# A change to a kernel

A Trainium2 kernel in raw Bass. Each change is traced through the code before it is run; then its result is given, and at the end why.

## The kernel

This version passes the check below. Parts that the changes do not touch are left out, as marked.

~~~python
import math
from contextlib import ExitStack
import concourse.bass as bass
from concourse import mybir
F32 = mybir.dt.float32
BF16 = mybir.dt.bfloat16
PART = mybir.dt.float32r
I32 = mybir.dt.int32
ALU = mybir.AluOpType
ACT = mybir.ActivationFunctionType
AX = mybir.AxisListType
P = 128
B, T, D = 2, 1024, 256
N = B * T
C = D // P
W = 512
NCH = N // W
CPB = T // W
DI, DS, DC, DR = 512, 64, 4, 64
CI = DI // P
PAIR = 2
DB = P // PAIR
G, NB = DS // PAIR, DI // DB
QT = W // P
# ... lines 25 to 27 left out
TAPS = 3
# ... lines 29 to 38 left out
        self.sem, self.base = sem, 0
    def at(self, k):
        return self.base + k
# ... lines 42 to 45 left out
        self.nc, self.ctx, self.signals, self.names = nc, ctx, {}, 0
    def sb(self, name, shape, dt=F32, ctx=None):
        self.names += 1
        return (ctx or self.ctx).enter_context(self.nc.sbuf_tensor(f"{name}_{self.names}", shape, dt))
# ... lines 50 to 53 left out
def spread(ap, k):
    p, n = ap.shape
    return ap.rearrange("p (a n) -> p a n", a=1).broadcast_to([p, k, n])
# ... lines 57 to 68 left out
def norm(k, src, dst, centre=True, eps=EPS, weight=None, bias=None, loads=(), later=(), later_in=None, fills=(),
         tiles=(), beside=(), out=None, arrives=None, then=None):
    nc, ps = k.nc, k.ps
# ... lines 72 to 78 left out
    with ExitStack() as ctx:
# ... lines 80 to 108 left out
        def _(pe):
# ... lines 110 to 156 left out
            for n, t in enumerate(tiles):
# ... lines 158 to 172 left out
                if t.after:
                    pe.wait_ge(went_by.sem, went_by.at(t.after))
# ... lines 175 to 238 left out
        def _(act):
# ... lines 240 to 243 left out
            def root(c):
# ... lines 245 to 319 left out
    nc, ps = k.nc, k.ps
# ... lines 321 to 437 left out
class Gathered:
# ... lines 439 to 443 left out
    def fetch(self, pool):
        per = W // P
# ... lines 446 to 468 left out
class Projected:
# ... lines 470 to 475 left out
    def turn(self, pe, c):
        for m in range(C):
            prods = self.products(c, m)
# ... lines 479 to 489 left out
class Tile:
    def __init__(self, products, engine, take, rows=P, cols=W, copies=(), chunk=None, after=0, needs=None,
                 completes=None):
        self.products, self.engine, self.take, self.rows, self.cols = products, engine, take, rows, cols
        self.copies, self.chunk, self.after, self.needs, self.completes = copies, chunk, after, needs, completes
# ... lines 495 to 507 left out
def take_tiles(eng, name, k, tiles, beside=()):
    summed, taken, went_by = k.sig("summed"), k.sig("taken_" + name), k.sig("went_by")
    own, went = 0, 0
    for n, t in enumerate(tiles):
# ... lines 512 to 514 left out
        if t.after:
            eng.wait_ge(went_by.sem, went_by.at(t.after))
# ... lines 517 to 525 left out
class Pending:
    def __init__(self, fetch, invert, normalise, late, tiles, needs, attended, pairs, fetches, by_dma):
        self.invert, self.late = invert, late
        self.fetch, self.normalise, self.tiles, self.needs = fetch, normalise, tiles, needs
        self.attended, self.pairs, self.fetches, self.by_dma = attended, pairs, fetches, by_dma
def project(k, tiles, banks=8, pending=None, beside=()):
    nc, ps = k.nc, k.ps
    own = len(tiles)
    if pending:
        tiles = tiles + pending.tiles
# ... lines 536 to 540 left out
    for t in tiles:
        done[t.engine] += 1
        count.append(done[t.engine])
# ... lines 544 to 546 left out
    with nc.Block() as block:
        @block.tensor
        def _(pe):
            for n, t in enumerate(tiles):
                if t.after:
                    pe.wait_ge(went_by.sem, went_by.at(t.after))
# ... lines 553 to 563 left out
        def take_all(eng, name):
            for n, t in enumerate(tiles):
                if pending and base and name == "dve":
                    if n == 0:
                        pending.normalise(eng, until=pending.by_dma)
                    if n == len(tiles) - banks:
                        pending.normalise(eng, since=pending.by_dma)
# ... lines 571 to 597 left out
    followed.passed(sum(len(t.copies) for t in tiles))
    for name in taken:
        taken[name].passed(done[name])
    if pending:
        k.sig("fetched").passed(0 if base else 32)
# ... lines 603 to 607 left out
def copy_to(dst, func=ACT.Copy, scale=1.0):
    return lambda eng, bank: eng.activation(dst, bank, func, scale=scale)
def dve_copy_to(dst):
# ... lines 611 to 631 left out
def opening(k, a, XN, rms_w, loads):
    nc, ps, X = k.nc, k.ps, k.X
# ... lines 634 to 649 left out
    with ExitStack() as ctx:
# ... lines 651 to 703 left out
        def _(act):
# ... lines 705 to 707 left out
            def root(c):
# ... lines 709 to 730 left out
            root(0)
            square(2)
            root(1)
            square(3)
            square_again(0)
            root(2)
            root_again(0)
            root(3)
# ... lines 739 to 745 left out
        def _(dve):
            def centre(c):
                dve.wait_ge(mean_ready.sem, mean_ready.at(c + 1))
                dve.tensor_tensor(chunk(XN, c), chunk(X, c), spread(ps[:, c, :], C), ALU.subtract)\
# ... lines 750 to 758 left out
            def scale(c):
                dve.wait_ge(rstd_ready.sem, rstd_ready.at(c + 1))
                dve.tensor_tensor(chunk(XN, c), chunk(XN, c), spread(rstd[:, c, :], C), ALU.mult)\
# ... lines 762 to 782 left out
            for f, (root, _) in enumerate(LOG1P_PAIRS):
                dve.memset(k.roots[:, f:f + 1], root).then_inc(set_up.sem, 1)
# ... lines 785 to 787 left out
            dve.tensor_copy(k.ident16[:], k.ident[:]).then_inc(cast.sem, 1)
            dve.tensor_copy(k.late_key[:], masks[:, 0, :]).then_inc(cast.sem, 1)
# ... lines 790 to 805 left out
        def _(pool):
            for c in range(BY_POOL):
                pool.wait_ge(rstd_ready.sem, rstd_ready.at(c + 1))
                pool.tensor_tensor(chunk(XN, c), chunk(XN, c), spread(rstd[:, c, :], C), ALU.mult)\
# ... lines 810 to 827 left out
def mamba(k, a, zs, w_out):
    X = k.X
    with ExitStack() as ctx:
        room = [k.sb(n, [P, QT, NB, PAIR, DB], ctx=ctx) for n in ("dbu_even", "dbu_odd")]
        flat = [r[:, :, :, :, :].rearrange("p a b c d -> p (a b c d)") for r in room]
        XN = flat[0].rearrange("p (c n) -> p c n", c=C)
# ... lines 834 to 839 left out
        for b in range(B):
            with ExitStack() as bctx:
                mamba_batch(k, b, a, room, flat, w, zs, w_out, vec, A, diag, bctx)
def scan_weights(a, flat):
    sizes = (C * 2 * DI, CI * (DR + 2 * DS), DI)
    at = [sum(sizes[:n]) for n in range(4)]
# ... lines 846 to 849 left out
def mamba_batch(k, b, a, room, flat, w, zs, w_out, vec, A, diag, ctx):
# ... lines 851 to 857 left out
    with ExitStack() as c2:
        scan_inputs(k, b, flat, xn, w, vec, A, diag, zs, (zs, w_out) if b else None, du_t, b_t, near, room[0], c2)
    reload = []
    if b + 1 < B:
        reload = scan_weights(a, flat[1])[1]
        reload.append((flat[0][:, 0:C * T].rearrange("p (c n) -> p c n", c=C), k.xn_rows))
    with ExitStack() as c2:
        scan(k, b, A, room, du_t, b_t, near, diag, zs, reload, c2)
def out_products(zs, w_out, h, m):
    return [(w_out[:, c, m * P:(m + 1) * P], zs[:, c, h * W:(h + 1) * W]) for c in range(CI)]
def scan_inputs(k, b, flat, xn, w, vec, A, diag, zs, earlier, du_t, b_t, near, first_dbu, ctx):
    nc, ps = k.nc, k.ps
# ... lines 870 to 875 left out
    whole = k.sb("c_whole", [DS, T], ctx=ctx)
    poly = k.sb("sp_poly", [P, CI, W], ctx=ctx)
    PAIRS, ROOM = len(LOG1P_PAIRS), 3
# ... lines 879 to 887 left out
    SOFT = PAIRS + 3
# ... lines 889 to 896 left out
    def by_dve(tile):
# ... lines 898 to 904 left out
    takes_dve = [t for t in order if by_dve(t)]
# ... lines 906 to 908 left out
    def log_factors(dve, h, which):
        e, n = e_[:, h], h * SOFT
        for f in which:
            b = LOG1P_PAIRS[f][1]
            dve.wait_ge(squared.sem, squared.at(h * PAIRS + f + 1))
            if f:
                dve.wait_ge(soft.sem, soft.at(n + f))
            dve.scalar_tensor_tensor(poly[:], square[:, (h * PAIRS + f) % ROOM], b, poly[:] if f else e,
                                     ALU.add, ALU.mult).then_inc(soft.sem, 1)
    def log_sum(dve, h):
        x, e, n = delta[:, :, h * W:(h + 1) * W], e_[:, h], h * SOFT
        dve.wait_ge(soft.sem, soft.at(n + PAIRS))
        dve.scalar_tensor_tensor(poly[:], e, LOG1P_REAL, poly[:], ALU.add, ALU.mult).then_inc(soft.sem, 1)
        dve.wait_ge(soft.sem, soft.at(n + PAIRS + 1))
        dve.wait_ge(taken.sem, taken.at(take_no["delta", h, CI - 1]))
        dve.scalar_tensor_tensor(x, poly[:], LOG1P_LEAD, x, ALU.mult, ALU.add).then_inc(soft.sem, 1)
    def times_u(dve, h):
        cols, n = slice(h * W, (h + 1) * W), h * SOFT
        x = delta[:, :, cols]
        dve.wait_ge(soft.sem, soft.at(n + PAIRS + 2))
        dve.wait_ge(u_stored.sem, u_stored.at(16 * (h + 1)))
        dve.tensor_tensor(u[:, :, cols], x, u[:, :, cols], ALU.mult).then_inc(soft.sem, 1)
    with nc.Block() as block:
        @block.tensor
        def _(pe):
            if b:
                pe.wait_ge(again.sem, again.at(16 * 4))
            for n, (kind, h, m) in enumerate(order):
                if n >= 8:
                    old = order[n - 8]
                    sem = taken_dve if by_dve(old) else taken
# ... lines 940 to 971 left out
        def _(act):
# ... lines 973 to 1000 left out
            def squares(h, which):
                for f in which:
                    n = h * PAIRS + f
                    if n >= ROOM:
                        old_h, old_f = divmod(n - ROOM, PAIRS)
# ... lines 1006 to 1063 left out
        def _(dve):
# ... lines 1065 to 1080 left out
            def take_c(h):
                take(("C", h, 0), whole[:, h * W:(h + 1) * W], rows=DS)
# ... lines 1083 to 1096 left out
            log_factors(dve, 1, range(PAIRS))
# ... lines 1098 to 1113 left out
        def _(sp):
# ... lines 1115 to 1122 left out
            def store_c(h):
                cols = slice(h * W, (h + 1) * W)
                sp.wait_ge(taken_dve.sem, taken_dve.at(take_no["C", h, 0]))
                sp.dma_start(k.c_rows[b][:, cols], whole[:, cols]).then_inc(c_stored.sem, 16)
            def store_delta(h):
                cols = slice(h * W, (h + 1) * W)
                sp.wait_ge(soft.sem, soft.at(h * SOFT + PAIRS + 2))
# ... lines 1130 to 1153 left out
    squared.passed(CPB * PAIRS)
# ... lines 1155 to 1170 left out
def scan(k, b, A, room, du_t, b_t, near, diag, zs, reload, ctx):
    nc, ps = k.nc, k.ps
# ... lines 1173 to 1176 left out
    MADE_AT = [sum(1 for n in range(SLICES) if max(0, n - 1) <= b) for b in range(NB)]
# ... lines 1178 to 1191 left out
    def count(signal, q, i, per, n):
        return i * per + signal.at(q * LOOPS * per + n)
    def at(i, n):
        return slice(i + n, i + n + 1) if isinstance(i, int) else bass.ds(i + n, 1)
# ... lines 1196 to 1201 left out
    def product(q, i, g, n, t):
# ... lines 1203 to 1207 left out
        return (room[(g + 1) % 2][:, t, :, n, :], du_t[:, chunk, :].rearrange("p (b d) -> p b d", d=DB),
                b_t[:, chunk, at(i * (GB * PAIR), (g + 1) * PAIR + n)])
    with nc.Block() as block:
# ... lines 1211 to 1237 left out
        def _(pool):
            def body(q, i):
                for quad in range(QUADS):
# ... lines 1241 to 1249 left out
                    pool.tensor_tensor(x, x, spread(c_bc[:, g, :], 4), ALU.mult).then_inc(weighed.sem, 1)
# ... lines 1251 to 1299 left out
        def _(pe):
            pe.sem_inc(turned.sem, 1)
            pe.sem_inc(summed.sem, RING)
            def skip(q):
# ... lines 1304 to 1306 left out
                for c in range(CI):
                    mm = pe.matmul(ps[:, ACC + c, :], diag[:, c, :], hs[:, U_SLOT, c, :], start=True, stop=False,
                                   skip_group_check=True)
                mm.then_inc(skipped.sem, 1)
            def turn(q, i, s):
# ... lines 1312 to 1315 left out
                for t in range(QT):
                    mm = pe.transpose(ps[:, DBU + s % RING, t * P:(t + 1) * P],
                                      room[g % 2][:, t, blk, :, :].rearrange("p n d -> p (n d)"), k.ident[:])
                mm.then_inc(turned.sem, 1)
            def sums(q, i, quad):
                pe.wait_ge(weighed.sem, count(weighed, q, i, QUADS, quad + 1))
                for j in range(4):
                    lo = j % 2 * DB
                    mm = pe.matmul(ps[lo:lo + DB, ACC + quad % 2 * 2 + j // 2, :], k.sel2[:, :],
                                   hs[:, quad % RING, j, :], start=False, stop=False, skip_group_check=True)
# ... lines 1326 to 1354 left out
class Job:
    def __init__(self, q, kk, v, out):
        self.q, self.kk, self.v, self.out, self.masked = q, kk, v, out, False
def attention(k, jobs, nk, causal, recip, root, lag, wo, ctx, beside=(), by_pe=0):
    nc, ps = k.nc, k.ps
    KT = (nk + P - 1) // P
    GROUPS = H // 4
    OSB = 4
    krows = min(P, nk)
    for job in jobs:
        if not job.masked:
            job.qx = k.sb("qx", [P, 2, C, T], ctx=ctx)
            job.kx = k.sb("kx", [P, 2, C, nk], ctx=ctx)
# ... lines 1368 to 1370 left out
    pick = k.sb("pick", [P, 2, 2, P], ctx=ctx) if by_pe else None
# ... lines 1372 to 1377 left out
    stored = [k.sig(f"o_stored{n}") for n in range(OSB)]
    fetched, attended, went_by = k.sig("fetched"), k.sig("attended"), k.sig("went_by")
    SLOTS = recip.shape[1]
    fetched_pool = [k.sig(f"fetched_pool{n}") for n in range(SLOTS)]
    PAIRS = len(jobs) * CPB * C
    places = [(e, qc, c) for e in range(len(jobs)) for qc in range(CPB) for c in range(C)]
    by_dma = PAIRS - by_pe
    by_pool = by_dma if by_pe else PAIRS - 1
    picks_made, picked = k.sig("picks_made"), k.sig("picked")
    def fetch_sums(queue, here, pair):
        e, qc, c = places[pair]
        cols = slice(qc * W, (qc + 1) * W)
        parts = k.o_rows[e, c, :, :, cols].rearrange("(j w) r t -> w j r t", w=2)
        queue.dma_start(jobs[e].q[:, c, cols], parts[0]).then_inc(here.sem, 16)
        queue.dma_start(recip[:, pair % SLOTS, :], parts[1]).then_inc(here.sem, 16)
    def normalise(dve, pair):
# ... lines 1394 to 1398 left out
        else:
            dve.wait_ge(fetched.sem, fetched.at(32))
# ... lines 1401 to 1403 left out
    steps_of, ends = [], []
    for job in jobs:
        for qc in range(CPB):
            tiles = range(min(KT, (qc + 1) * W // P) if causal else KT)
            for group in range(GROUPS):
                for t in tiles:
                    steps_of.append((job, qc, group, t, max(0, t * P - qc * W) if causal else 0, t == 0,
                                     t == tiles[-1]))
                ends.append(len(steps_of))
# ... lines 1413 to 1419 stand in the diff
        @block.tensor
        def _(pe):
            def scores(s):
                job, qc, group, t, first, _, _ = steps_of[s]
                diag = causal and t * P >= qc * W
                c, par = divmod(group, 2)
                if s == second:
                    pe.wait_ge(max_in.sem, max_in.at(16 * H // 4))
                if s:
                    pe.wait_ge(weighed.sem, weighed.at(2 * s - 1))
                for j in range(4):
                    m = 2 * s + j // 2
                    rows = slice(32 * j, 32 * j + 32)
                    mm = pe.matmul(ps[0:krows, 2 * (m % 3) + j % 2, first:W], job.kx[rows, par, c, t * P:t * P + krows],
                                   job.qx[rows, par, c, qc * W + first:(qc + 1) * W], start=True, stop=True)
                    if not diag:
                        mm.then_inc(score.sem, 1)
                for j in range(4 if diag else 0):
                    m = 2 * s + j // 2
                    mm = pe.matmul(ps[:, 2 * (m % 3) + j % 2, first:first + P], k.ident16[:], k.early_query[:],
                                   start=False, stop=True, skip_group_check=True)
                    mm.then_inc(score.sem, 1)
            def sums(s):
                job, qc, group, t, first, opens, closes = steps_of[s]
                n = ends.index(next(e for e in ends if e > s))
# ... lines 1445 to 1449 left out
                for j in range(4):
                    mm = pe.matmul(ps[32 * j:32 * j + 32, 6 + n % 2, first:W], job.vh[:, group, j, t, :],
                                   prob[:, (2 * s + j // 2) % 4, j % 2, first:W],
                                   start=opens, stop=closes, skip_group_check=True)
# ... lines 1454 to 1463 left out
            if by_pe:
                pe.wait_ge(picks_made.sem, picks_made.at(6))
            for pair in range(by_dma, PAIRS):
                for par in range(2):
                    n = 2 * pair + par
                    pe.wait_ge(copied.sem, copied.at(n + 1))
                    for w in (1, 0):
                        pe.matmul(ps[:, 2 * (pair - by_dma) + w, :], pick[:, w, par, :], osb[:, n % OSB, :],
                                  start=(par == 0), stop=(par == 1)).then_inc(picked.sem, 1)
        @block.scalar
        def _(act):
# ... lines 1475 to 1481 left out
            if by_pe:
                act.activation(root[:, 0, 0:1], k.eps[:, 0:1], ACT.Abs_reciprocal_sqrt)
        @block.vector
        def _(dve):
# ... lines 1486 to 1489 left out
            if by_pe:
# ... lines 1491 to 1493 left out
                for w, par, rows_of in ((0, 1, even), (1, 0, odd)):
                    for half in range(2):
                        dve.tensor_scalar(by_halves(pick[:, w, par, :])[:, :, half, :], ident[:, :, 1 - half, :],
                                          rows_of, None, ALU.mult).then_inc(picks_made.sem, 1)
            for n in range(NG):
                dve.wait_ge(used.sem, used.at(ends[n]))
                if n >= OSB:
                    dve.wait_ge(stored[n % OSB].sem, stored[n % OSB].at(16 * (n // OSB)))
                dve.tensor_copy(osb[:, n % OSB, :], ps[:, 6 + n % 2, :]).then_inc(copied.sem, 1)
                for step in range(2 * n, min(2 * n + 2, len(beside))):
# ... lines 1504 to 1510 stand in the diff
            for pair in range(by_pool):
                for n in (2 * pair, 2 * pair + 1):
                    pool.wait_ge(stored[n % OSB].sem, stored[n % OSB].at(16 * (n // OSB + 1)))
                if pair >= SLOTS:
                    pool.wait_ge(attended.sem, attended.at(2 * (pair - SLOTS + 1)))
                fetch_sums(pool, fetched_pool[pair % SLOTS], pair)
        @block.sync
        def _(sp):
            sp.wait_ge(rows_copied.sem, rows_copied.at(1))
            later.put_rows(sp, 1)
            for n in range(2 * by_dma):
                sp.wait_ge(copied.sem, copied.at(n + 1))
                c, par = divmod(n % GROUPS, 2)
# ... lines 1524 to 1532 stand in the diff
    score.passed(4 * NS)
    weighed.passed(2 * NS)
    used.passed(NS)
    copied.passed(NG)
    went_by.passed(len(beside))
    for n, s in enumerate(stored):
        s.passed(16 * len(range(n, 2 * by_dma, OSB)))
    picks_made.passed(6 if by_pe else 0)
    picked.passed(4 * by_pe)
    late = range(in_time[-1] + 1 if in_time else 0, PAIRS)
    inverted, refined = k.sig("inverted"), k.sig("refined")
    def wait_fetched(eng, pair):
# ... lines 1545 to 1547 left out
        else:
            eng.wait_ge(fetched.sem, fetched.at(32))
    def invert_late(act):
        for n, pair in enumerate(late):
            if pair < by_dma:
                wait_fetched(act, pair)
                total = recip[:, pair % SLOTS, :]
            else:
                total = ps[:, 2 * (pair - by_dma) + 1, :]
            act.activation(root[:, n, :], total, ACT.Abs_reciprocal_sqrt).then_inc(inverted.sem, 1)
            act.wait_ge(inverted.sem, inverted.at(2 * n + 1))
            act.activation(root[:, n, :], root[:, n, :], ACT.Square).then_inc(inverted.sem, 1)
    def normalise_late(dve, until=PAIRS, since=0):
        for n, pair in enumerate(late):
# ... lines 1562 to 1564 left out
            x, total, inverse = jobs[e].q[:, c, qc * W:(qc + 1) * W], recip[:, pair % SLOTS, :], root[:, n, :]
            unscaled, sums_in = x, total
            if pair < by_dma:
                wait_fetched(dve, pair)
            else:
                unscaled, sums_in = [ps[:, 2 * (pair - by_dma) + w, :] for w in range(2)]
            dve.wait_ge(inverted.sem, inverted.at(2 * n + 2))
            dve.tensor_tensor(total, sums_in, inverse, ALU.mult).then_inc(refined.sem, 1)
            dve.wait_ge(refined.sem, refined.at(2 * n + 1))
            dve.scalar_tensor_tensor(inverse, total, 2.0, inverse, ALU.subtract, ALU.mult).then_inc(refined.sem, 1)
            dve.wait_ge(refined.sem, refined.at(2 * n + 2))
            dve.scalar_tensor_tensor(x, unscaled, -1.0, inverse, ALU.mult, ALU.mult).then_inc(attended.sem, 2)
    tiles, needs = [], []
    for e, job in enumerate(jobs):
        for h in range(CPB):
            for m in range(C):
                prods = [(wo[:, c, m * P:(m + 1) * P], job.q[:, c, h * W:(h + 1) * W]) for c in range(C)]
# ... lines 1582 to 1588 stand in the diff
    def __init__(self, k, jobs, negmax, rows, max_in):
        self.k, self.jobs, self.negmax, self.rows, self.max_in = k, jobs, negmax, rows, max_in
        self.tiles = T // P
        self.part = len(jobs) * self.tiles // 2
        self.banks = self.part // 4
    def turn(self, pe, part, bank):
        for n in range(self.part):
            at = part * self.part + n
# ... lines 1597 to 1600 left out
        at = slice(part * self.part * P, (part + 1) * self.part * P)
        return dve.tensor_copy(self.rows[:].rearrange("p e t -> p (e t)")[:, at],
                               self.k.ps[0:H, bank:bank + self.banks, :].rearrange("p a b -> p (a b)"))
    def put_rows(self, sp, part):
        e, first = part * self.part // self.tiles, part * self.part % self.tiles * P
        cols = slice(first, first + self.part * P)
        for group in range(H // 4):
            c, par = divmod(group, 2)
            spare = 16 * (1 - par)
            sp.dma_start(self.jobs[e].qx[spare:P:32, par, c, cols], self.rows[4 * group:4 * group + 4, e, cols])\
              .then_inc(self.max_in[part].sem, 16)
def maxima(k, jobs, nk, causal, prob, negmax, later, ctx):
    nc, ps = k.nc, k.ps
    TILES = T // P
    STRIPS = 4
    masked_act, masked_dve, v_spread = k.sig("masked_act"), k.sig("masked_dve"), k.sig("v_spread")
    scored, maxed, turned, joined = k.sig("scored"), k.sig("maxed"), k.sig("turned"), k.sig("max_joined")
# ... lines 1618 to 1621 left out
    to_mask = [job for job in jobs if not job.masked]
    fills = []
    for e in range(NJ):
        for t in range(TILES):
            n = (t + 1) * P if causal else nk
            for o in range(0, n, W):
                m = min(W, n - o)
                per = 4 if m <= W // 4 else 2 if m <= W // 2 else 1
                for g in range(0, 4, per):
                    fills.append((e, t, o, m, W // per, range(g, g + per), causal and o + m == n))
    PART = NJ * TILES // 2
# ... lines 1633 to 1639 stand in the diff
        @block.scalar
        def _(act):
            for job in to_mask:
                act.activation(job.qx[:, 0], job.q, ACT.Copy, scale=k.heads[:, 0:1]).then_inc(masked_act.sem, 1)
                act.activation(job.kx[:, 0], job.kk, ACT.Identity, scale=k.heads[:, 2:3],
                               bias=k.heads[:, 4:5]).then_inc(masked_act.sem, 1)
        @block.gpsimd
        def _(pool):
# ... lines 1648 to 1650 left out
            for e, job in enumerate(jobs):
                pool.memset(job.vh[:], 1.0).then_inc(v_spread.sem, 1)
                pool.wait_ge(v_spread.sem, v_spread.at(5 * e + 1))
                for group in range(H // 4):
                    c, par = divmod(group, 2)
                    pool.tensor_copy(job.vh[:, group, :, :, 0:DK],
                                     job.v[:].rearrange("p t (c j r d) -> p c r j t d", c=C, j=4, r=2)[:, c, par])\
# ... lines 1658 to 1662 left out
        def _(pe):
            for f, fill in enumerate(fills):
                if fill is None:
                    pe.wait_ge(maxed.sem, maxed.at(f - 1))
                    later.turn(pe, 0, STRIPS * (f % 2)).then_inc(turned.sem, 1)
                    continue
                e, t, o, m, room, groups, masked = fill
                qx, kx = jobs[e].qx, jobs[e].kx
                if to_mask and (t, o, groups[0]) == (0, 0, 0):
                    pe.wait_ge(masked_act.sem, masked_act.at(2 * e + 2))
                    pe.wait_ge(masked_dve.sem, masked_dve.at(2 * e + 2))
                if f >= 2:
                    pe.wait_ge(maxed.sem, maxed.at(f - 1))
                for n, group in enumerate(groups):
                    c, par = divmod(group, 2)
                    at = n * room
                    for j in range(STRIPS):
                        strip = slice(32 * j, 32 * j + 32)
                        mm = pe.matmul(ps[:, STRIPS * (f % 2) + j, at:at + m], qx[strip, par, c, t * P:(t + 1) * P],
# ... lines 1682 to 1690 stand in the diff
                dve.tensor_scalar(job.qx[:, 1], job.q, k.heads[:, 1:2], None, ALU.mult).then_inc(masked_dve.sem, 1)
                dve.tensor_scalar(job.kx[:, 1], job.kk, k.heads[:, 3:4], k.heads[:, 5:6], ALU.mult, ALU.add)\
                   .then_inc(masked_dve.sem, 1)
            for f, fill in enumerate(fills):
                if fill is None:
                    dve.wait_ge(turned.sem, turned.at(1))
                    later.copy(dve, 0, STRIPS * (f % 2)).then_inc(maxed.sem, 1)
                    continue
                e, t, o, m, room, groups, _ = fill
                per = len(groups)
                banks = ps[:, STRIPS * (f % 2):STRIPS * (f % 2) + STRIPS, 0:per * room]\
                    .rearrange("p j (g n) -> p j g n", g=per)
                to = (far if o else negmax)[:, e, t, :].rearrange("p (g j) -> p j g", j=STRIPS)
                dve.wait_ge(scored.sem, scored.at(scores_to[f]))
                dve.tensor_reduce(to[:, :, groups[0]:groups[0] + per], banks[:, :, :, 0:m], AX.X, ALU.max,
                                  negate=True).then_inc(maxed.sem, 1)
            if WIDE:
                dve.wait_ge(maxed.sem, maxed.at(NF))
# ... lines 1709 to 1719 left out
    scored.passed(scores_to[-1])
    maxed.passed(NF)
# ... lines 1722 to 1726 left out
def cross(k, a, zs, w_out):
    X = k.X
    with ExitStack() as ctx:
        XN = k.sb("XN", [P, C, N], ctx=ctx)
# ... lines 1731 to 1733 left out
        root = k.sb("recip_root", [P, 4, W], ctx=ctx)
        jobs, tiles = [], []
        for b in range(B):
# ... lines 1737 to 1740 left out
            job.kx = k.sb("kx", [P, 2, C, S2], ctx=ctx)
            job.masked = True
            jobs.append(job)
# ... lines 1744 to 1748 left out
        def keys(job, m):
            def take(dve, bank):
                dve.tensor_scalar(job.kx[:, 0, m, :], bank, k.heads[:, 2:3], k.heads[:, 4:5], ALU.mult, ALU.add)
                return dve.tensor_scalar(job.kx[:, 1, m, :], bank, k.heads[:, 3:4], k.heads[:, 5:6], ALU.mult, ALU.add)
            return take
        steps(k, "chain", [("dve", lambda e, job=job: e.memset(job.v[:], 0.0)) for job in jobs])
        for b, job in enumerate(jobs):
            for h in range(CPB):
                for m in range(C):
                    prods = [(w[0][:, c, m * P:(m + 1) * P], XN[:, c, b * T + h * W:b * T + (h + 1) * W])
                             for c in range(C)]
                    tiles.append(Tile(prods, "act", queries(job, m, slice(h * W, (h + 1) * W)), chunk=b * CPB + h))
        for b, job in enumerate(jobs):
            for m in range(C):
                prods = [(w[1][:, c, m * P:(m + 1) * P], cx[:, c, b * S2:(b + 1) * S2]) for c in range(C)]
                tiles.append(Tile(prods, "dve", keys(job, m), cols=S2))
            prods = [(cx[:, c, b * S2:(b + 1) * S2], w[2][:, c, :]) for c in range(C)]
            tiles.append(Tile(prods, "dve", dve_copy_to(job.v[0:S2, 0, :]), rows=S2, cols=D))
        norm(k, X, XN, loads=[(cx[:], a["ctx"])] + [(t[:], a["cross_" + n]) for t, n in zip(w, "qkvo")], tiles=tiles,
             arrives=Projected(k, tuple(range(NCH - CPB, NCH)), lambda c, m: out_products(zs, w_out, c - (NCH - CPB), m)))
        pending = attention(k, jobs, S2, False, recip, root, 9, w[3], ctx, by_pe=2)
        project(k, [], pending=pending)
def decoder(k, a, out):
    X = k.X
    with ExitStack() as ctx:
        H2 = k.sb("H2", [P, C, N], ctx=ctx)
        vec = k.sb("ffn_vec", [P, C, 4 + TAPS], ctx=ctx)
        with ExitStack() as c1:
            HN = k.sb("HN", [P, C, N], ctx=c1)
            w = k.sb("w_attn", [P, C, 3 * D], ctx=c1)
            swap = k.sb("swap", [P, P], ctx=c1)
            wo = k.sb("w_proj", [P, C, D], ctx=c1)
            rope = k.sb("rope", [P, 2, T], ctx=c1)
            norm_twice(k, X, H2, HN, vec[:, :, 0], vec[:, :, 1],
                       [(vec[:], a["ffn_vec"]), (w[:], a["ffn_attn"]), (wo[:], a["ffn_proj"]), (rope[:], a["rope"]),
# ... lines 1784 to 1790 stand in the diff
                with ExitStack() as c2:
                    pending = causal_batch(k, b, HN, hc, H2, vec, w, wo, swap, rope, qs[b], recip, root, pending, c2)
            project(k, [], pending=pending)
        room = [k.sb(n, [P, size], ctx=ctx)[:, :]
                for n, size in (("hn_then_ff", C * N), ("rows_then_linear", C * N + N // P))]
        w1, w2 = room[0][:, 0:C * FF], room[0][:, C * FF:C * FF + FF // P * D]
        sizes = (C * 3 * D, C * D, C, P)
        at = [sum(sizes[:n]) for n in range(len(sizes) + 1)]
        w, wo, bias, same = [room[1][:, at[n]:at[n + 1]] for n in range(len(sizes))]
        w, wo = w.rearrange("p (c n) -> p c n", c=C), wo.rearrange("p (c n) -> p c n", c=C)
        experts(k, a, H2, vec, room[0].rearrange("p (c n) -> p c n", c=C), room[1].rearrange("p (t d) -> p t d", d=D + 1),
# ... lines 1802 to 1806 left out
        feed_forward(k, a, t1, t2, room[0].rearrange("p (f n) -> p f n", n=W), out)
def taps(HN, hc, vec, b):
    ops = []
    for h in range(CPB):
        lo, hi = h * W, (h + 1) * W
        for c in range(C):
            x, y = HN[:, c, b * T:(b + 1) * T], hc[b][:, c, :]
            ops.append(lambda e, c=c, x=x, y=y, lo=lo, hi=hi: e.tensor_scalar(
                y[:, lo:hi], x[:, lo:hi], vec[:, c, 6:7], None, ALU.mult))
            for d in (1, 2):
                ops.append(lambda e, c=c, x=x, y=y, d=d, lo=max(lo, d), hi=hi: e.scalar_tensor_tensor(
                    y[:, lo:hi], x[:, lo - d:hi - d], vec[:, c, 6 - d:7 - d], y[:, lo:hi], ALU.mult, ALU.add))
    return ops
def causal_batch(k, b, HN, hcs, H2, vec, w, wo, swap, rope, q, recip, root, pending, ctx):
# ... lines 1821 to 1824 left out
    job.kx = k.sb("kx", [P, 2, C, T], ctx=ctx)
    job.masked = True
    hc = hcs[b]
    PER_HALF = C * TAPS
    with ExitStack() as c2:
# ... lines 1830 to 1835 left out
        def query(x, m, cols, par):
            return lambda e: e.activation(job.qx[:, par, m, cols], x, ACT.Copy, scale=k.heads[:, par:par + 1])
        def key(x, m, cols, par):
            return lambda e: e.activation(job.kx[:, par, m, cols], x, ACT.Identity, scale=k.heads[:, 2 + par:3 + par],
                                          bias=k.heads[:, 4 + par:5 + par])
        tiles = []
        for h in range(CPB):
            cols = slice(h * W, (h + 1) * W)
            first = len(tiles)
            for n, dst in enumerate((q, kk)):
                for m in range(C):
# ... lines 1847 to 1860 stand in the diff
def experts(k, a, H2, vec, HN, rows, late):
    nc, ps, X = k.nc, k.ps, k.X
    FT = FF // P
    TT = N // P
    NT = TT + E_ - 1
    with ExitStack() as ctx:
        wv = k.sb("w_wv", [P, E_ * C * 2 * FF], ctx=ctx)
        wp = k.sb("w_down", [P, E_ * FT * D], ctx=ctx)
        wr = k.sb("w_router", [P, C, E_], ctx=ctx)
        before = k.sb("before", [P, P], ctx=ctx)
# ... lines 1871 to 1887 left out
    nc, ps = k.nc, k.ps
# ... lines 1889 to 1992 left out
class Beat:
    def __init__(self, i, c):
        self.i, self.c = i, c
    def times(self, per, extra=0):
        return per * self.c + extra if self.i is None else self.i * (2 * per) + (per * self.c + extra)
    def wait(self, eng, signal, per, extra):
        if self.i is not None or per * self.c + extra > 0:
            eng.wait_ge(signal.sem, self.times(per, signal.base + extra))
    def next(self, n=1):
        return Beat(self.i, self.c + n)
def run_tiles(k, wv, wp, rows, slot, slot_f, places, expert, weights_in, NT, late, ctx):
    nc, ps = k.nc, k.ps
# ... lines 2005 to 2035 left out
    with nc.Block() as block:
# ... lines 2037 to 2077 left out
        def _(pe):
# ... lines 2079 to 2107 left out
            def down_half(tile, h, e):
# ... lines 2109 to 2111 left out
                for f in range(HT):
                    mm = pe.matmul(ps[:, OUT, 0:D], hid_t[:, h, f, :],
                                   wp[:, bass.ds(e * (FT * D) + (h * HT + f) * D, D)],
                                   start=(h == 0 and f == 0), stop=(h == 1 and f == HT - 1), skip_group_check=True)
# ... lines 2116 to 2119 left out
            def body(tile, p, before, now, after):
                opens = tile.i is None and tile.c == 0
                if after is not None and not opens:
# ... lines 2123 to 2127 left out
                if after is not None and not opens:
                    gate_value(tile.next(), 1 - p, 0, after)
                down_half(tile, 0, now)
                turn_hidden(tile, 1)
                if opens:
                    turn_x(tile.next(), 1 - p)
                    gate_value(tile.next(), 1 - p, 0, after)
# ... lines 2135 to 2208 left out
def linear(k, w, wo, bias, same, w1, w2, t1, t2, space):
    nc, ps, X = k.nc, k.ps, k.X
    with ExitStack() as ctx:
        XN = k.sb("XN", [P, C, N], ctx=ctx)
# ... lines 2213 to 2216 left out
        tiles = []
        for h in range(NCH):
            for t in range(h * W // P, (h + 1) * W // P):
                x = [XN[:, c, t * P:(t + 1) * P] for c in range(C)]
                tiles.append(Tile([(x[c], w[:, c, D:2 * D]) for c in range(C)], "act",
                                  copy_to(kt[:, t, :], ACT.Relu), cols=D, chunk=h))
                tiles.append(Tile([(x[c], w[:, c, 2 * D:3 * D]) for c in range(C)], "dve",
                                  lambda e, bank, t=t: e.tensor_copy(
                                      vt[:, t, :, 0:P], bank.rearrange("p (c n) -> p c n", c=C)), cols=D, chunk=h))
            for m in range(C):
                prods = [(w[:, c, m * P:(m + 1) * P], XN[:, c, h * W:(h + 1) * W]) for c in range(C)]
                tiles.append(Tile(prods, "act", copy_to(q[:, m, h * W:(h + 1) * W], ACT.Relu), chunk=h))
# ... lines 2229 to 2231 left out
        tiles.insert(SCALE, Tile([(k.inv[:], s[:])], "dve", lambda e, bank: e.tensor_scalar(
            r[:], bank, D / (D * FF), 1e-8, ALU.mult, ALU.max), cols=2, after=2))
# ... lines 2234 to 2238 left out
        norm(k, X, XN, fills=[(vt[:, :, :, P:P + 1], 1.0)], tiles=tiles, beside=beside,
# ... lines 2240 to 2247 left out
        tiles = []
        for b in range(B):
            for c in range(C):
                tok = range(b * T // P, (b + 1) * T // P)
                tiles.append(Tile([(kt[:, t, c * P:(c + 1) * P], vt[:, t, c, :]) for t in tok], "dve", by_head(b, c),
                                  cols=P + 1))
        project(k, tiles)
        r0 = k.sb("root", [P, 2, W], ctx=ctx)
        r0sq = k.sb("root_sq", [P, 2, W], ctx=ctx)
        recip = k.sb("recip", [P, 2, W], ctx=ctx)
        summed, root, root_sq = k.sig("lin_summed"), k.sig("lin_root"), k.sig("lin_root_sq")
# ... lines 2259 to 2262 left out
        with nc.Block() as block:
# ... lines 2264 to 2288 left out
            def _(act):
                for n in range(NT):
# ... lines 2291 to 2293 left out
                    act.activation(r0[:, n % 2, :], ps[:, Z + n % 2, :], ACT.Abs_reciprocal_sqrt,
                                   bias=k.eps[:, 1:2]).then_inc(root.sem, 1)
                    act.wait_ge(root.sem, root.at(n + 1))
# ... lines 2297 to 2320 left out
        for s in (summed, root, root_sq, attended, projected, added):
            s.passed(NT)
        newton.passed(2 * NT)
def cross_one(k, a):
    nc, ps, X = k.nc, k.ps, k.X
    G = W // P
    with ExitStack() as ctx:
        XN = k.sb("XN", [P, C, N], ctx=ctx)
# ... lines 2329 to 2342 left out
        tiles = []
        for h in range(NCH):
            for m in range(C):
                prods = [(w[:, c, m * P:(m + 1) * P], XN[:, c, h * W:(h + 1) * W]) for c in range(C)]
                tiles.append(Tile(prods, "act", relu(xp[:, m, h * W:(h + 1) * W], m), chunk=h))
        for m in range(C):
            tiles.append(Tile([(w[:, c, m * P:(m + 1) * P], cx[:, c, :]) for c in range(C)], "act",
                              relu(yp[:, m, :], m), cols=B * S2))
        norm(k, X, XN, loads=[(w[:], a["one_w"]), (bias[:], a["one_bias"]), (cx[:], a["ctx"]),
                              (ct[0:S2, :, :], a["ctx_rows"])]
             + [(mask_in[:, b, :], a["mask"][b:b + 1, :].broadcast_to([P, S2])) for b in range(B)], fills=[(pt[:], 0.0)], tiles=tiles)
        scored, shifted, exped, weighed = k.sig("one_scored"), k.sig("one_shifted"), k.sig("one_exp"), k.sig("one_weighed")
# ... lines 2355 to 2359 left out
        with nc.Block() as block:
            @block.tensor
            def _(pe):
                def scores(h):
# ... lines 2364 to 2369 left out
                    mm.then_inc(scored.sem, 1)
# ... lines 2371 to 2377 left out
                def values(h):
# ... lines 2379 to 2388 left out
                for h in range(NCH):
                    turn(h)
                    if h:
                        values(h - 1)
                values(NCH - 1)
# ... lines 2394 to 2408 left out
            def _(dve):
                def shift(h):
                    dve.wait_ge(scored.sem, scored.at(h + 1))
# ... lines 2412 to 2446 left out
        for s in (scored, shifted, exped, weighed, turned, copied):
# ... lines 2448 to 2460 left out
class FeedForward:
    PARTS, LAG, RING, BANKS, SLOTS = 2, 3, 4, 4, 6
    def __init__(self, k, XN, w1, w2, b1, b2, hid, ctx):
# ... lines 2464 to 2469 left out
        self.FT, self.NG, self.rests = FF // P, NCH * (FF // P), 0
    def multiply(self, pe, centred, newton):
        k, FT = self.k, self.FT
        def first(g):
# ... lines 2474 to 2480 left out
            prods = [(c, part) for c in range(C) for part in range(self.PARTS)]
            for c, part in prods:
                mm = pe.matmul(k.ps[:, g % self.BANKS, :], self.w1[:, c * FF + f * P:c * FF + (f + 1) * P],
                               self.x_parts[:, h % 2, part, c, :], start=((c, part) == prods[0]),
                               stop=((c, part) == prods[-1]))
# ... lines 2486 to 2500 left out
        for g in range(self.NG + self.LAG):
            if g < self.NG:
# ... lines 2503 to 2519 left out
    def by_scalar(self, act):
# ... lines 2521 to 2531 left out
        for g in range(self.NG):
# ... lines 2533 to 2544 left out
    def by_vector(self, dve):
# ... lines 2546 to 2552 left out
        for g in range(self.NG):
# ... lines 2554 to 2559 left out
    def passed(self):
        for s in (self.x_first, self.x_split):
            s.passed(NCH)
        for s in (self.summed, self.bent, self.split, self.used):
            s.passed(self.NG)
        self.added.passed(NCH * C)
        self.rest.passed(2 * self.rests)
def feed_forward(k, a, w1, w2, hid, out):
    with ExitStack() as ctx:
        XN = k.sb("XN", [P, C, N], ctx=ctx)
# ... lines 2570 to 2580 left out
def build(nc, a, out, stages=None):
    ctx = ExitStack()
    with ctx:
        k = Core(nc, ctx)
        k.ps = ctx.enter_context(nc.psum_tensor("ps", [P, 8, W], F32))
# ... lines 2586 to 2595 left out
        k.ident16 = k.sb("ident16", [P, P], BF16)
        k.late_key = k.sb("late_key", [P, P], BF16)
# ... lines 2598 to 2693 left out
~~~

## The check

Each version is built for the chip and then run in the instruction-level simulator with its race detector on. The run must end, and the outputs must be finite and agree with the reference within bounds. A version can fail by a data race, a semaphore race, a deadlock, NaN or inf, wrong values, a read of memory that it has not written, or a refusal by the build. The simulator fills memory that was never written with NaN and refuses most reads of bytes that still belong to an earlier tile.

## Change 1, to the kernel above

~~~diff
--- before.py
+++ after.py
@@ -1413,7 +1413,8 @@
     NS, NG = len(steps_of), len(ends)
     max_in = k.sig("max_in1")
     second = ends[NG // 2 - 1]
-    in_time = [(n - lag) // 2 for n in range(NG) if n % 2 == 1 and n >= lag]
+    in_time_until = NG if by_pe else NG - 1
+    in_time = [(n - lag) // 2 for n in range(in_time_until) if n % 2 == 1 and n >= lag]
     with ExitStack() as c2:
         osb = k.sb("osb", [P, OSB, W], ctx=c2)
         block = c2.enter_context(nc.Block())
@@ -1504,7 +1505,7 @@
                     if step:
                         dve.wait_ge(went_by.sem, went_by.at(step))
                     beside[step](dve).then_inc(went_by.sem, 1)
-                if n % 2 == 1 and n >= lag:
+                if n % 2 == 1 and lag <= n < in_time_until:
                     normalise(dve, (n - lag) // 2)
         @block.gpsimd
         def _(pool):
@@ -1524,9 +1525,11 @@
                 qc = n // GROUPS % CPB
                 sp.dma_start(k.o_rows[n // GROUPS // CPB, c, :, par * DK:(par + 1) * DK, qc * W:(qc + 1) * W],
                              osb[:, n % OSB, :]).then_inc(stored[n % OSB].sem, 16)
-            for s in range(OSB):
-                sp.wait_ge(stored[s].sem, stored[s].at(16 * len(range(s, 2 * by_dma, OSB))))
+            if by_pe:
+                for s in range(OSB):
+                    sp.wait_ge(stored[s].sem, stored[s].at(16 * len(range(s, 2 * by_dma, OSB))))
         c2.pop_all().close()
+    last_stored = [(stored[n % OSB].sem, stored[n % OSB].at(16 * (n // OSB + 1))) for n in (NG - 2, NG - 1)]
     max_in.passed(16 * H // 4)
     rows_turned.passed(1)
     rows_copied.passed(1)
@@ -1582,7 +1585,11 @@
                 tiles.append(Tile(prods, "dve", add_bank(job.out[:, m, h * W:(h + 1) * W])))
                 needs.append((e * CPB + h + 1) * C)
     fetches = [(fetched_pool[s], len(range(s, by_pool, SLOTS))) for s in range(SLOTS)]
-    return Pending(None if by_pe else lambda sp: fetch_sums(sp, fetched, PAIRS - 1), invert_late, normalise_late,
+    def fetch_last(sp):
+        for sem, n in last_stored:
+            sp.wait_ge(sem, n)
+        fetch_sums(sp, fetched, PAIRS - 1)
+    return Pending(None if by_pe else fetch_last, invert_late, normalise_late,
                    len(late), tiles, needs, attended, PAIRS,
                    fetches, by_dma)
 class MaxRows:
@@ -1633,7 +1640,7 @@
     early = 2 + max(f for f, (e, t, *_) in enumerate(fills) if e * TILES + t < PART)
     fills.insert(early, None)
     NF = len(fills)
-    scores_to = [STRIPS * sum(len(fill[5]) for fill in fills[:f + 1] if fill) for f in range(NF)]
+    scores_to = [STRIPS * sum(1 if fill[6] else len(fill[5]) for fill in fills[:f + 1] if fill) for f in range(NF)]
     with ExitStack() as c2:
         far = k.sb("negmax_far", [P, NJ, TILES, H], ctx=c2)
         block = c2.enter_context(nc.Block())
@@ -1682,9 +1689,11 @@
                                        kx[strip, par, c, o:o + m], start=True, stop=True)
                         if not masked:
                             mm.then_inc(scored.sem, 1)
-                    for j in range(STRIPS if masked else 0):
-                        pe.matmul(ps[:, STRIPS * (f % 2) + j, at + m - P:at + m], k.ident16[:], k.late_key[:],
-                                  start=False, stop=True, skip_group_check=True).then_inc(scored.sem, 1)
+                per = len(groups)
+                for j in range(STRIPS if masked else 0):
+                    ends = ps[:, STRIPS * (f % 2) + j, 0:per * room].rearrange("p (g n) -> p g n", g=per)[:, :, m - P:m]
+                    pe.matmul(ends, k.ident16[:], spread(k.late_key[:], per),
+                              start=False, stop=True, skip_group_check=True).then_inc(scored.sem, 1)
         @block.vector
         def _(dve):
             for job in to_mask:
@@ -1784,7 +1793,7 @@
                         (swap[:], a["swap"]), (k.empty[:, D:D + 1], a["no_token"])])
             qs = [k.sb("q", [P, C, T], ctx=c1) for b in range(B)]
             recip = k.sb("recip", [P, 2, W], ctx=c1)
-            root = k.sb("recip_root", [P, 1, W], ctx=c1)
+            root = k.sb("recip_root", [P, 2, W], ctx=c1)
             hc = [k.sb("hc", [P, C, T], ctx=c1) for b in range(B)]
             pending = None
             for b in range(B):
@@ -1847,14 +1856,21 @@
                     prods = [(w[:, c, n * D + m * P:n * D + (m + 1) * P], hc[:, c, cols]) for c in range(C)]
                     tiles.append(Tile(prods, "dve", rotate(dst[:, m, cols], crossed[:, n, m, :], cols),
                                       after=0 if b else PER_HALF * (h + 1)))
+            values = []
+            by_dve = b == 0 and h == CPB - 1
             for t in range(4 * h, 4 * h + 4):
                 prods = [(hc[:, c, t * P:(t + 1) * P], w[:, c, 2 * D:3 * D]) for c in range(C)]
-                tiles.append(Tile(prods, "act", copy_to(v[:, t, :]), cols=D, after=0 if b else PER_HALF * (h + 1)))
+                values.append(Tile(prods, "dve" if by_dve else "act", (dve_copy_to if by_dve else copy_to)(v[:, t, :]),
+                                   cols=D, after=0 if b else PER_HALF * (h + 1)))
+            if not by_dve:
+                tiles += values
             for n, (dst, masked) in enumerate(((q, query), (kk, key))):
                 for m in range(C):
                     x = dst[:, m, cols]
                     tiles.append(Tile([(swap[:], crossed[:, n, m, :])], "dve", add_bank(x), needs=first + n * C + m,
                                       copies=[masked(x, m, cols, par) for par in range(2)]))
+            if by_dve:
+                tiles += values
         project(k, tiles, pending=pending, beside=taps(HN, hcs, vec, 0) if b == 0 else ())
     return attention(k, [job], T, True, recip, root, 3, wo, ctx,
                      beside=taps(HN, hcs, vec, b + 1) if b + 1 < B else (), by_pe=0 if b + 1 < B else 1)
~~~

### Trace

**Step 1. Inventory.**
- Hunk 1: `in_time_until` is `NG`, or `NG - 1` without `by_pe`. It touches `in_time`, and so `late`.
- Hunk 2: the DVE loop's guard follows it.
- Hunk 3: the SP drain of `stored` is kept only under `by_pe`. `last_stored` holds two (semaphore, count) pairs.
- Hunk 4: `fetch_last` waits on these, then fetches pair `PAIRS - 1`.
- Hunk 5: `scores_to` counts 4 for a masked fill.
- Hunk 6: one mask matmul per bank, after the group loop, over all groups.
- Hunk 7: `recip_root` goes from `[P,1,W]` to `[P,2,W]`.
- Hunk 8: for b = 0, h = 1, the four value tiles go to DVE, placed after the swap tiles.

**Step 2. Which pairs become late.** Four row strips, C = 2 and two parities give GROUPS = 4. Causal batch 0 has one job, so NG = 8, PAIRS = 4, lag = 3, `by_pe` = 0.
- Before: n = 3, 5, 7 gave pairs 0, 1, 2; late was [3].
- Now: `range(7)` gives n = 3, 5, pairs 0 and 1; late is [2, 3].

The DVE guard `lag <= n < in_time_until` also skips n = 7, so the two agree. `root[:, n, :]` takes n = 0, 1, which hunk 7 makes room for. Batch 1 has `by_pe` = 1 and stays at pairs 0 to 2. Cross has NG = 16, lag 9, `by_pe` = 2 and is unchanged.

**Step 3. Does pair 2 get its data?** `by_pool` = 3, SLOTS = 2. Pool fetches pairs 0, 1, 2; for pair 2 it waits `attended` >= 2, met by pair 0 in the block. Pair 2 lands in `recip` slot 0. Inside the block DVE no longer waits for its DMA. Both `invert_late` and `normalise_late` call `wait_fetched(…, pair)` first. Its branch for pool pairs is not printed; the printed `else` is the SP pair's, and cross's late pairs 4 and 5 are pool-fetched. Pair 3 lands in slot 1, after pair 1 was normalised inside the block. The late loop waits `inverted` 2 and 4 and `refined` 1 to 4, as `2 * n + …` counts. The `passed` calls for these are left out, though `len(late)` is handed to `Pending`.

**Step 4. Tiles that use the late pairs.** `needs` is 2 for h = 0 and 4 for h = 1. Pairs 0 and 1 supply the first inside the block; each late pair adds 2 to `attended`. No cycle shows: pair 3's fetch depends only on stores already issued.

**Step 5. Is the DRAM read after the stores?** Pair 3 is (0, qc 1, c 1), written by n = 6 and 7. `last_stored` gives `stored[2].at(32)` and `stored[3].at(32)`. It is computed before `s.passed(...)` moves the base, so the counts are absolute and right. DMA issue order does not put this read after the stores' writes, and `sp.wait_ge(sem, n)` ahead of `fetch_sums` is the needed wait. Stores 0 to 5 were waited for by Pool. The next increments of `stored` are issued by SP after these waits.

**Step 6. Does anything overwrite `osb` while stores 6 and 7 read it?** The drain is gone for `by_pe` = 0, and `c2.pop_all().close()` frees `osb`. The next block is batch 1's `project`. Its buffers start from the batch context's base; `osb` lay above that context's buffers plus `job.vh` and `prob`. `vh` is [P, 4, 4, 8, 32], 16 KiB if four-byte, and `prob` is [P, 4, 2, 512], 16 KiB likewise. Batch 1's scratch `crossed` [P, 2, 2, 512] is 8 KiB at about the place where `vh` stood. Lines 1821 to 1824 and 1830 to 1835 are not printed, so the full sum cannot be formed; the printed part leaves a gap. Later blocks come after `fetch_last`, whose waits prove the stores ended.

**Step 7. Counts in `maxima`.** For masked fills the score matmuls do not increment; the mask loop runs j = 0..3 outside the group loop, one increment each. So 4 per masked fill, and `1 if fill[6]` times STRIPS gives 4. For t = 0 (per 4) it was 16, now 4; for t = 4, o = 0 (unmasked, per 1) it is 4. `scored.passed(scores_to[-1])` follows. The masks are last in the fill, and the Trainium skill's TensorE page says matmuls complete in program order, so DVE's wait covers the scores too.

**Step 8. Operand shapes.** per = 4: room 128, m 128, output [128, 4, 128] at 0:128. per = 2: room 256, m 256, columns 128:256 of each half. per = 1: one block. `spread(k.late_key[:], per)` is [128, per, 128] with a zero step. Both stay within 512 columns and one bank. Columns equal the old `at + m - P:at + m`. The local names `per` and `ends` are assigned before use.

**Step 9. Do the masks still add?** Each group's score matmul has `start=True`. The skill's PSUM page says such a matmul clears the written-bits over the whole bank on its quadrants. Earlier, each group's mask followed its own scores. Now for t = 0 groups 0 to 3 run first; group 3's start clears the bits of groups 0 to 2. The mask with `start=False` then adds for group 3 but overwrites the diagonal blocks of groups 0 to 2. At per = 2 the first group of each fill suffers the same. At per = 1 nothing changes.

**Step 10. Where does the wrong number go?** The overwritten block holds the mask alone; if, as its use suggests, that is 0 where allowed and strongly negative elsewhere, its maximum is 0. Thus `negmax` there is the negative of the maximum of 0 and the earlier keys' scores. These values go only through `MaxRows.put_rows` into spare rows of `job.qx`, as a per-query, per-head shift of the scores. The attention applies its own mask with `k.early_query` right after its own `start=True` matmuls, one to a bank. The sums come from the 1.0 columns of `vh` with the same `prob`, so the shift cancels in the quotient. It would matter only if scores exceeded about 80 in magnitude and `exp` overflowed or vanished; inputs after a norm make that unlikely, though their scale is not printed. All cells are finite and written.

**Step 11. Value tiles on DVE.** `first` is set before them, so `needs=first + n * C + m` still names the q and k tiles. `after` = 12 equals the 12 taps, already awaited by the earlier rotate tiles of h = 1. `dve_copy_to(v[:, t, :])` moves PSUM to SBUF, legal for VectorE. `v` is next read in `maxima`'s block, after this one ends. Counting goes by `done[t.engine]`.

**Step 12. Weighing.** Waits and counts close. The real defect is step 9's lost scores, which alters only a softmax shift and cancels. Remaining risk: large scores (F), or freed `osb` overlapped by unseen buffers (B). The riskiest new access is pair 3's DRAM fetch, closed by `sp.wait_ge(sem, n)` in `fetch_last`. The forecast is a pass.

Verdict before the run: it passes the check (chance of passing: 70 in 100).

### Result

The version produced NaN or inf.

~~~text
NonfiniteError: dt.float32@ps_set:[[4096, 128], [1, 1024]]_acted has 113 nonfinite elements, 0.086212158203125%
~~~

## Trying a fix

Step 9 found the lost scores; step 10 named the overflow. The `[1, 1024]` operand ending in `_acted` spans two banks, likely `exp`; 113 elements overflow under too small a maximum. The repair needs one bit-clearing matmul per bank, keeping the merged mask: `start` only at `n == 0`.

~~~diff
--- before.py
+++ after.py
@@ -1687,5 +1687,6 @@
                         strip = slice(32 * j, 32 * j + 32)
                         mm = pe.matmul(ps[:, STRIPS * (f % 2) + j, at:at + m], qx[strip, par, c, t * P:(t + 1) * P],
-                                       kx[strip, par, c, o:o + m], start=True, stop=True)
+                                       kx[strip, par, c, o:o + m], start=(n == 0), stop=True,
+                                       skip_group_check=True)
                         if not masked:
                             mm.then_inc(scored.sem, 1)
~~~

Group 0 clears each bank's bits; later groups occupy disjoint columns, overwrite there and set their bits, so the one mask matmul adds to every group's scores. The increments and `scores_to` stay the same, and no space is added. The remaining risk is a second fault the overflow hid: batch 1 writing where freed `osb` is still read by stores 6 and 7. The printed sizes suggest a gap, so a pass is likely. Chance of passing: 85 in 100.

The patched version passed the check.

The pass confirms that clearing the bits once per bank in each fill restores the scores of every group; the patched version was not run on a chip. This cures the fault and gives up no part of the change: the merged mask and its count in `scores_to` stay. The run does not identify the activation, a guess marked "likely", and no hunk was tested alone. Where the try says "Group 0 clears each bank's bits", it is the first group of each fill (`n == 0`) that does so, for instance group 2 in the second fill at `per` = 2. No other printed place shows the slip.

## Why change 1 failed

The rule is the PSUM page's: a `start=True` matmul clears the written-bits of its whole bank on its quadrants, and a later `start=False` matmul overwrites where the bit is clear. The passing kernel was protected by masking each group before the next group's start. By the same page a chip would lose these scores silently, so it is harmed too (not run).

The trace in hindsight. Step 9 found the fault; step 10 dismissed it. It says that the shift "cancels in the quotient" and that trouble needs scores above "about 80", which "inputs after a norm make that unlikely". The size was assumed, not checked, although the step admits that the scale is not printed.

Cancellation holds only while every exponential is finite and their sum does not vanish. The printed code gave a reason for care: `maxima` computes a maximum for each query and head, over the keys of its diagonal block too, and `put_rows` feeds it into `job.qx`. The norm bounds the input of the projections, not the product of queries and keys. For t = 0 no earlier keys exist, so for groups 0 to 2 no score is left in the shift.

Step 12 repeats the false step in saying that the defect "alters only a softmax shift and cancels". It lists large scores as a remaining risk and still forecasts a pass. The counts recomputed in steps 2 and 7 and the shapes of step 8 hold. The other risk it named, `osb` freed early, rests on lines that the patched version keeps, and its run reported no fault there.

To carry over. When mask matmuls are moved behind several `start=True` matmuls that share a bank, check which written-bits each start has cleared. A softmax shift that loses scores cancels only if the exponentials stay finite and do not all vanish, so do not excuse it without a bound on the scores.
